# A change to a kernel

A Trainium2 kernel in raw Bass. Each change is traced through the code before it is run; then its result is given, and at the end why.

## The inputs

The reference program's inputs, by name, type and shape:

~~~text
L0_attn_hidden_states: float32 [8, 512, 128]
L0_attn_Wq: float32 [128, 128]
L0_attn_Wk: float32 [128, 128]
L0_attn_Wv: float32 [128, 128]
L0_attn_conv_q: float32 [128, 4]
L0_attn_conv_k: float32 [128, 4]
L0_attn_conv_v: float32 [128, 4]
L0_attn_Wb: float32 [4, 128]
L0_attn_Wmix: float32 [4, 128]
L0_attn_norm_w: float32 [32]
L0_attn_Wo: float32 [128, 128]
L0_ffn_weight: float32 [128, 128]
L0_ffn_bias: float32 [128]
L1_attn_time_decay: float32 [128]
L1_attn_time_first: float32 [128]
L1_attn_time_mix_k: float32 [1, 1, 128]
L1_attn_time_mix_v: float32 [1, 1, 128]
L1_attn_time_mix_r: float32 [1, 1, 128]
L1_attn_Wk: float32 [128, 128]
L1_attn_Wv: float32 [128, 128]
L1_attn_Wr: float32 [128, 128]
L1_attn_Wo: float32 [128, 128]
L1_ffn_wqkv: float32 [2, 128, 1536]
L1_ffn_q_scale: float32 [2, 64]
L1_ffn_k_scale: float32 [2, 64]
L1_ffn_wo: float32 [2, 512, 128]
L1_ffn_ln_g: float32 [2, 128]
L1_ffn_ln_b: float32 [2, 128]
L1_ffn_w1: float32 [2, 128, 682]
L1_ffn_b1: float32 [2, 682]
L1_ffn_w2: float32 [2, 341, 128]
L1_ffn_b2: float32 [2, 128]
L2_attn_Wqkv: float32 [8, 24]
L2_attn_bqkv: float32 [24]
L2_attn_Wr: float32 [128, 128]
L2_attn_br: float32 [128]
L2_ffn_g1: float32 [128]
L2_ffn_g2: float32 [128]
L2_ffn_w_down: float32 [128, 64]
L2_ffn_wq: float32 [64, 64]
L2_ffn_wk: float32 [64, 64]
L2_ffn_wv: float32 [64, 64]
L2_ffn_w_up: float32 [64, 128]
L2_ffn_router_w: float32 [128, 8]
L2_ffn_w1: float32 [8, 128, 256]
L2_ffn_w2: float32 [8, 256, 128]
L2_ffn_w3: float32 [8, 128, 256]
L3_attn_wq: float32 [128, 128]
L3_attn_wk: float32 [128, 128]
L3_attn_wv: float32 [128, 128]
L3_attn_wo: float32 [128, 128]
L3_ffn_w_gate: float32 [352, 128]
L3_ffn_w_up: float32 [352, 128]
L3_ffn_w_down: float32 [128, 352]
~~~

## The kernel

This version passes the check below. Parts that the changes do not touch are left out, as marked.

~~~python
from contextlib import ExitStack
import concourse.bass as bass
from concourse import mybir
F32 = mybir.dt.float32
U32 = mybir.dt.uint32
BF16 = mybir.dt.bfloat16
ALU = mybir.AluOpType
ACT = mybir.ActivationFunctionType
AX = mybir.AxisListType.X
NSEQ, S, D = 8, 512, 128
PAIR = 2
NIT = NSEQ // PAIR
NT = S // 128
LN_EPS = 1e-5
MASKED = -1e30
class Steps:
    def __init__(self, eng, sem):
        self.eng, self.sem, self.n = eng, sem, 0
    def __call__(self, ins):
        self.n += 1
        return ins.then_inc(self.sem, 1)
    def settle(self):
        self.eng.wait_ge(self.sem, self.n)
# ... lines 24 to 26 left out
    def __init__(self, nc):
        self.nc, self.live = nc, []
    def take(self, prefix, names):
        if len(self.live) == 2:
            self.live.pop(0).close()
        ctx = ExitStack()
        self.live.append(ctx)
        return semaphores(self.nc, ctx, prefix, names)
# ... lines 35 to 46 left out
    def sb(name, shape, dt=F32):
        return ctx.enter_context(nc.sbuf_tensor(name, shape, dt))
# ... lines 49 to 51 left out
    b.xn = sb("x_norm", [128, PAIR, NT, D])
# ... lines 53 to 59 left out
    b.ident = sb("ident", [128, 128])
# ... lines 61 to 69 left out
    def keep(dst, pattern, base, part, compare=ALU.is_ge, fill=0.0):
        own(pool.affine_select(out=dst, in_=dst, compare_op=compare, fill=fill, base=base,
                               pattern=pattern, channel_multiplier=part))
# ... lines 73 to 96 left out
LN_SEMS = " pre_var pre_rstd xn_ready xT_psum xT_ready y_ready post_var post_rstd dve_own act_own pool_own "
# ... lines 98 to 102 left out
def row_stats(dve, step, b, p, src, eps=LN_EPS):
# ... lines 104 to 110 left out
def pre_norm(dve, step, b, s, x=None):
# ... lines 112 to 120 left out
def post_norm(dve, step, b, s, y, x=None):
# ... lines 122 to 142 left out
def transpose_x(pe, b, ready, done, src, bank):
    for p in range(PAIR):
        pe.wait_ge(ready, p + 1)
        for j in range(NT):
            last = pe.transpose(bank[p][:, j * 128:(j + 1) * 128], src[:, p, j, :], b.ident[:])
        last.then_inc(done, 1)
def copy_xT(act, b, s, bank, dst=None):
# ... lines 150 to 161 left out
def l0_attn(nc, b, w, before):
    with ExitStack() as ctx:
        def sb(name, shape):
            return ctx.enter_context(nc.sbuf_tensor("l0a_" + name, shape, F32))
# ... lines 166 to 199 left out
        def rows(g, n=1):
# ... lines 201 to 203 left out
        def spread(x):
            return x.unsqueeze(2).to_broadcast([128, x.shape[1], HD32])
        block = ctx.enter_context(nc.Block(no_gpsimd_drain=True))
# ... lines 207 to 245 left out
            step = Steps(dve, s["dve_own"])
# ... lines 247 to 449 left out
        def _(pe):
# ... lines 451 to 474 left out
            for n in range(PAIR * NT):
                p, j = n // NT, n % NT
                for h in range(H4):
                    for g in range(4):
                        keys = fT[rows(h), p, 1, j * 128 + 32 * g:j * 128 + 32 * g + 32]
# ... lines 480 to 491 left out
            for p in range(PAIR):
                if p:
                    pe.wait_ge(s["d_read"], H4)
                for j in range(NT):
                    for h in range(H4):
                        ins = pe.matmul(n_bank[p][h][:, tokens(j)], fT[rows(h), p, 1, tokens(j)],
# ... lines 498 to 518 left out
            def products(p):
                for j in range(NT):
                    for h in range(H4):
                        ins = pe.matmul(qk_bank[h][:, tokens(j)], fT[rows(h), p, 1, tokens(j)],
# ... lines 523 to 529 left out
            def solved(turn):
# ... lines 531 to 536 left out
                for i in range(8):
                    for level, g in now:
                        part, col, lhs, src, done = levels[level]
# ... lines 540 to 561 left out
            for j in range(NT):
# ... lines 563 to 569 left out
                for p in range(PAIR):
                    if j:
                        pe.wait_ge(s["un_ready"], nth(j - 1, p))
                    if j + 1 < NT:
                        pe.matmul(st_bank[p][:, 0:128], tok[:, p, 0, t], fresh(j, p), start=j == 0, stop=True,
                                  skip_group_check=True).then_inc(s["state_psum"], 1)
# ... lines 576 to 582 left out
                for p in range(PAIR):
                    if j:
                        pe.wait_ge(s["o_read"], nth(j - 1, p))
                        pe.matmul(o_bank[p][:, 0:128], fT[:, p, 0, t], state[:, p, (j - 1) % 2], start=True, stop=True,
                                  skip_group_check=True)
# ... lines 588 to 602 left out
SIGN, MAGNITUDE, EXPONENT = 0x80000000, 0x7FFFFFFF, 0x7F800000
class Quantizer:
    def __init__(self, block, top, floor, unit, signed):
        self.block, self.top, self.floor, self.unit, self.signed = block, top, floor, unit, signed
    def __call__(self, dve, step, src, dst, am, inv, v, pw, t, r):
        def blocks(a):
            return a.rearrange("p (n k) -> p n k", k=self.block)
        def spread(a):
            return a.unsqueeze(2).to_broadcast([a.shape[0], a.shape[1], self.block])
        rows, n = src.shape
        magic = 1.5 * 2.0 ** 23 * self.unit
        step(dve.tensor_reduce(am, blocks(src), AX, ALU.max, apply_absolute_value=True))
        step.settle()
        step(dve.tensor_scalar(am, am, 1.0 / self.top, self.floor, ALU.mult, ALU.max))
        step.settle()
        step(dve.reciprocal(inv, am))
        step.settle()
        step(dve.tensor_tensor(blocks(v), blocks(src), spread(inv), ALU.mult))
        step.settle()
        step(dve.tensor_scalar(pw.bitcast(U32), v.bitcast(U32), EXPONENT, None, ALU.bitwise_and))
        if not self.signed:
            step(dve.tensor_scalar(t.bitcast(U32), v.bitcast(U32), MAGNITUDE, None, ALU.bitwise_and))
        step.settle()
        if not self.signed:
            step(dve.tensor_scalar(pw, pw, 1.0, magic, ALU.max, ALU.mult))
            step.settle()
            step(dve.scalar_tensor_tensor(r, t, 1.0 - 2.0 ** -24, pw, ALU.mult, ALU.add))
            step.settle()
            step(dve.tensor_tensor(r, r, pw, ALU.subtract))
            step.settle()
            step(dve.scalar_tensor_tensor(r.bitcast(U32), v.bitcast(U32), SIGN, r.bitcast(U32),
                                          ALU.bitwise_and, ALU.bitwise_or))
            step.settle()
            return dve.tensor_tensor(blocks(dst), blocks(r), spread(am), ALU.mult)
        w = v
        step(dve.tensor_scalar(pw, pw, 1.0, None, ALU.max))
        step.settle()
        step(dve.scalar_tensor_tensor(r, pw, magic, w, ALU.mult, ALU.add))
        step.settle()
        step(dve.scalar_tensor_tensor(r, pw, magic, r, ALU.mult, ALU.subtract, reverse1=True))
        step.settle()
        step(dve.tensor_tensor(t, r, w, ALU.subtract))
        step.settle()
        step(dve.scalar_tensor_tensor(pw, t, 2.0 / self.unit, pw, ALU.mult, ALU.is_equal))
        step.settle()
        step(dve.tensor_tensor(t, t, pw, ALU.mult))
        step.settle()
        step(dve.scalar_tensor_tensor(r, t, -2.0, r, ALU.mult, ALU.add))
        step.settle()
# ... lines 652 to 657 stand in the diff
    return w
def l0_ffn(nc, b, w, before):
    with ExitStack() as ctx:
        def sb(name, shape):
            return ctx.enter_context(nc.sbuf_tensor("l0f_" + name, shape, F32))
        am, inv = sb("am", [128, PAIR, S // 32]), sb("inv", [128, PAIR, S // 32])
        scratch = [sb(f"q{k}", [128, PAIR, S]) for k in range(4)]
        xq = sb("xq", [128, PAIR, NT, D])
        bank = [ctx.enter_context(nc.psum_tensor(f"l0f_T{p}", [128, 512], F32)) for p in range(PAIR)]
        y = [ctx.enter_context(nc.psum_tensor(f"l0f_y{p}", [128, 512], F32)) for p in range(PAIR)]
        s = b.sems.take("l0f", LN_SEMS + "xq_ready")
        block = ctx.enter_context(nc.Block(no_gpsimd_drain=True))
        @block.sync
        def _(sync):
            for sem in before:
                sync.sem_clear(sem)
# ... lines 674 to 678 left out
        def _(dve):
            step = Steps(dve, s["dve_own"])
            pre_norm(dve, step, b, s)
            for p in range(PAIR):
                dve.wait_ge(s["xn_ready"], p + 1)
                FP6(dve, step, b.xn[:, p].rearrange("p j d -> p (j d)"), xq[:, p].rearrange("p j d -> p (j d)"),
                    am[:, p, :], inv[:, p, :], *[x[:, p, :] for x in scratch]).then_inc(s["xq_ready"], 1)
# ... lines 686 to 690 left out
        def _(pe):
            transpose_x(pe, b, s["xq_ready"], s["xT_psum"], xq, bank)
            for p in range(PAIR):
                pe.wait_ge(s["xT_ready"], p + 1)
# ... lines 695 to 709 left out
def l1_attn(nc, b, w, before):
    with ExitStack() as ctx:
        def sb(name, shape):
            return ctx.enter_context(nc.sbuf_tensor("l1a_" + name, shape, F32))
        def bank(name):
            return [ctx.enter_context(nc.psum_tensor(f"l1a_{name}{p}", [128, 512], F32)) for p in range(PAIR)]
# ... lines 716 to 721 left out
        s = b.sems.take("l1a", LN_SEMS + "xk_ready xv_ready xr_ready k_ready v_ready r_ready "
                 "exp_k_ready exp_uk_ready exp_r_ready rwkv_ready")
        block = ctx.enter_context(nc.Block(no_gpsimd_drain=True))
        @block.sync
        def _(sync):
            for sem in before:
                sync.sem_clear(sem)
# ... lines 729 to 734 left out
        def _(dve):
            step = Steps(dve, s["dve_own"])
# ... lines 737 to 739 left out
            for p in range(PAIR):
# ... lines 741 to 744 left out
                for c, mix, ready in (("k", w["mk"], s["xk_ready"]), ("v", w["mv"], s["xv_ready"]), ("r", w["mr"], s["xr_ready"])):
                    dve.scalar_tensor_tensor(mixed[c][:, p, :], dx[:, p, :], mix[:, 0:1], last_x,
                                             ALU.mult, ALU.add).then_inc(ready, 1)
# ... lines 748 to 770 left out
        def _(act):
            copy_xT(act, b, s, y)
            for p in range(PAIR):
                act.wait_ge(s["k_ready"], p + 1)
# ... lines 775 to 779 left out
        def _(pe):
            transpose_x(pe, b, s["xn_ready"], s["xT_psum"], b.xn, y)
            for p in range(PAIR):
                for c, wc, ps, got, ready in (("k", w["wk"], k_ps, s["xk_ready"], s["k_ready"]),
# ... lines 784 to 786 left out
                    pe.matmul(ps[p][:, :], wc[:], mixed[c][:, p, :], start=True, stop=True).then_inc(ready, 1)
# ... lines 788 to 795 left out
INNER = H8 * HD64
HIDDEN = int(D * 4 * 2 / 3)
HID_ROWS = [(c, min(128, HIDDEN - c)) for c in range(0, HIDDEN, 128)]
CHUNKS = INNER // 128
# ... lines 800 to 802 left out
def l1_ffn_weights(nc, ctx, b, a):
# ... lines 804 to 808 left out
    w.neg_low = ctx.enter_context(nc.sbuf_tensor("l1f_neg_low", [128, 128], BF16))
    w.sel = ctx.enter_context(nc.sbuf_tensor("l1f_sel", [2 * H8, H8, 128], BF16))
    return w
def l1_ffn_constants(pool, own, w):
    def keep(dst, pattern, base, part, compare=ALU.is_ge, fill=0.0):
        own.settle()
        if len(pattern) > 1 and len(dst.shape) == 2:
            dst = dst.rearrange("p (a b) -> p a b", a=pattern[0][1])
        own(pool.affine_select(out=dst, in_=dst, compare_op=compare, fill=fill, base=base,
                               pattern=pattern, channel_multiplier=part))
    for m in (*w.neg_q, *w.neg_k, w.neg_low, w.sel):
        own(pool.memset(m[:], 0.0))
    def band(m, block):
        keep(m[:], [[1, 128]], 64 * block, -1, fill=MASKED)
        keep(m[:], [[-1, 128]], 64 - 64 * block, 1, fill=MASKED)
    band(w.neg_low, 1)
    for first, m in enumerate(w.neg_q):
        band(m, 0)
        if first:
# ... lines 828 to 838 stand in the diff
class LayerWeights:
    def __init__(self, nc, ctx, w):
        def sb(name, shape):
            return ctx.enter_context(nc.sbuf_tensor("l1f_" + name, shape, F32))
        self.dram = w.dram
        self.qkv, self.wo = sb("qkv", [128, 3 * INNER]), sb("wo", [128, CHUNKS, D])
        self.qk_scale = sb("qk_scale", [128, 4, HD64])
        self.tables = sb("tables", [128, 4, NT, HD64])
        self.w1, self.w2 = sb("w1", [128, 2 * HIDDEN]), sb("w2", [128, len(HID_ROWS), D])
        self.b1, self.b2 = sb("b1", [128, 2, len(HID_ROWS)]), sb("b2", [1, D])
        self.ln = sb("ln", [128, 2])
    def load_attention(self, sync, d, done):
# ... lines 851 to 854 left out
        for dst, src in moves:
            sync.dma_start(dst, src).then_inc(done, 16)
        return 16 * len(moves)
    def load_mlp(self, sync, d, done):
        g, n = self.dram, "L1_ffn_"
        moves = [(self.w1[:], g[n + "w1"][d]), (self.b2[:], g[n + "b2"][d]), (self.ln[:], g[n + "ln"][d])]
        for i, (c, rows) in enumerate(HID_ROWS):
# ... lines 862 to 865 left out
        for dst, src in moves:
            sync.dma_start(dst, src).then_inc(done, 16)
# ... lines 868 to 876 left out
def shifted_copy(act, b, s, p, hT, src):
    act.activation(hT[0:64, p, :], src[0:64, 0:S], ACT.Copy)
    act.activation(hT[64:128, p, 1:S], src[64:128, 0:S - 1], ACT.Copy).then_inc(s["hT_ready"], 1)
def l1_ffn_attention(nc, b, w, lw, d, before):
    with ExitStack() as ctx:
        def sb(name, shape, dt=F32):
            return ctx.enter_context(nc.sbuf_tensor(f"l1t{d}_" + name, shape, dt))
        def banks(name, n):
            return [ctx.enter_context(nc.psum_tensor(f"l1t{d}_{name}{p}", [128, 512], F32)) for p in range(n)]
# ... lines 886 to 891 left out
        v, v_low = sb("v", [128, PAIR, NT, H8, AUG64]), sb("v_low", [128, PAIR, NT, H8, AUG64])
        m = sb("m", [128, PAIR, H8])
        shift, shiftT = sb("shift", [128, PAIR, 2 * H8], BF16), sb("shiftT", [2 * H8, PAIR, 128], BF16)
# ... lines 895 to 897 left out
        ring, s_bank, o_bank = banks("ring", 4), banks("score", 2), banks("o", 2)
        y = ring[0:2]
        s = b.sems.take(f"l1t{d}", LN_SEMS + "weights mlp_weights h_zero hT_ready q_psum v_psum x_copied v_ready "
# ... lines 901 to 903 left out
        tiles = [(j, p) for j in range(NT) for p in range(PAIR)]
        T = len(tiles)
# ... lines 906 to 917 left out
        def read(what, n):
            if what.startswith("max"):
                return s["max_ready"], 2 * n + int(what[3:]) + 1
            name, value = {"q": ("x_copied", 2 * n + 1), "k": ("x_copied", 2 * n + 2), "v": ("v_ready", n + 1),
                           "qT": ("q_ready", n + 1), "kT": ("k_ready", n + 1), "shift": ("shiftT_ready", n + 1),
                           "o": ("oT_ready", n + 1), "y": ("tile_added", n + 1)}[what]
            return s[name], value
        block = ctx.enter_context(nc.Block(no_gpsimd_drain=True))
        @block.sync
        def _(sync):
            for sem in before:
                sync.sem_clear(sem)
            if d == 0:
                lw.load_attention(sync, d, s["weights"])
            else:
                sync.sem_inc(s["weights"], ATT_LOADS)
            lw.load_mlp(sync, d, s["mlp_weights"])
            for n, (j, p) in enumerate(tiles):
# ... lines 936 to 944 stand in the diff
        def _(pool):
            if d == 0:
                pow_rstd(pool, b, s)
            own = Steps(pool, s["pool_own"])
# ... lines 949 to 955 stand in the diff
        @block.vector
        def _(dve):
            step = Steps(dve, s["dve_own"])
            dve.memset(hT[64:128, :, 0:1], 0.0).then_inc(s["h_zero"], 1)
            if d == 0:
                pre_norm(dve, step, b, s)
            dve.wait_ge(s["weights"], ATT_LOADS)
            dve.tensor_tensor(tab[:], lw.tables[:], lw.qk_scale[:].unsqueeze(2).to_broadcast([128, 4, NT, HD64]),
                              ALU.mult).then_inc(s["tables_ready"], 1)
            dve.wait_ge(s["tables_ready"], 1)
            def rotate(n):
# ... lines 967 to 970 left out
                step(dve.tensor_tensor(rot[:, n % 2].rearrange("t c (h e) -> t c h e", h=H8),
                                       x[:].rearrange("t c (h e) -> t c h e", h=H8),
                                       tab[:, 0:4:2, j, :].unsqueeze(2).to_broadcast([128, 2, H8, HD64]), ALU.mult))
# ... lines 974 to 992 left out
            def maxima(n):
# ... lines 994 to 996 left out
                for u in range(2):
                    dve.wait_ge(s["m_bank_ready"], 2 * n + u + 1)
                    dve.tensor_reduce(m[:, p, 4 * u:4 * u + 4], bank_of(f"max{u}", n)[:, :].rearrange("q (c k) -> q c k", c=4),
                                      AX, ALU.max).then_inc(s["max_ready"], 1)
# ... lines 1001 to 1003 left out
                dve.scalar_tensor_tensor(shift[:, p, H8:], m[:, p, :], -1.0, shift[:, p, 0:H8], ALU.mult,
                                         ALU.subtract).then_inc(s["shift_ready"], 1)
            def finish(n):
# ... lines 1007 to 1017 left out
                for u in range(2):
                    ins = dve.tensor_tensor(heads[:, u], sums[u][:, :, 0:HD64],
                                            rec[:, 4 * u:4 * u + 4].unsqueeze(2).to_broadcast([128, 4, HD64]), ALU.mult)
                ins.then_inc(s["o_norm"], 1)
# ... lines 1022 to 1047 left out
        def _(act):
# ... lines 1049 to 1070 left out
            def turned_qk(n):
                j, p = tiles[n]
                qT, kT = (bank_of(what, n)[:, :].rearrange("f (c t) -> f c t", c=CHUNKS) for what in ("qT", "kT"))
                keys = slice(64 + j * 128, 64 + (j + 1) * 128)
# ... lines 1075 to 1121 left out
        def _(pe):
            if d == 0:
                transpose_x(pe, b, s["xn_ready"], s["xT_psum"], b.xn, y)
            else:
                for p in range(PAIR):
                    for j in range(NT):
                        last = pe.transpose(y[p][:, j * 128:(j + 1) * 128], b.xn[:, p, j, :], b.ident[:])
                    last.then_inc(s["xT_psum"], 1)
            pe.wait_ge(s["weights"], ATT_LOADS)
            pe.wait_ge(s["hT_ready"], PAIR)
            def take(what, n):
                i = place[what, n]
                if i >= 4:
                    sem, value = read(*takers[i - 4])
                    pe.wait_ge(sem, value)
                return bank_of(what, n)
# ... lines 1138 to 1151 left out
            def maxima(n):
# ... lines 1153 to 1159 left out
                for c in range(CHUNKS):
                    for u in range(2):
                        rows = slice(64 * u, 64 * u + 64)
                        for blk in range(2):
                            queries = slice(64 * blk, 64 * blk + 64)
# ... lines 1165 to 1181 left out
            def output(n):
                p, bank = tiles[n][1], take("y", n)
                pe.wait_ge(s["oT_ready"], n + 1)
                for c in range(CHUNKS):
                    last = pe.matmul(bank[:, 0:D], oT[:, p, c, :], lw.wo[:, c, :], start=c == 0, stop=c == CHUNKS - 1)
                last.then_inc(s["tile_psum"], 1)
            def values(n):
# ... lines 1189 to 1192 left out
                pe.wait_ge(s["v_low_ready"], v_low_done(n))
                for u in range(2):
                    use = 2 * n + u
                    pe.wait_ge(s["p_ready"], use + 1)
                    for c in range(CHUNKS):
                        for blk in range(2):
                            at = 128 * c + 64 * blk
                            last = pe.matmul(o_bank[u][64 * blk:64 * blk + 64, c * AUG64:(c + 1) * AUG64],
                                             P[:, use % 4, at:at + 64], (v if blk else v_low)[:, p, j, 2 * c + u, :],
                                             start=c == 0, stop=True, skip_group_check=True)
# ... lines 1203 to 1240 stand in the diff
                    project(n + 3, "qk")
                values(n)
                if n + 1 < T:
# ... lines 1244 to 1249 stand in the diff
                    output(n - 1)
                if n + 1 < T:
                    turn_shift(n + 1)
            turn_output(T - 1)
            output(T - 1)
        return s.values()
def l1_ffn_mlp(nc, b, lw, d, before):
    with ExitStack() as ctx:
        def sb(name, shape):
            return ctx.enter_context(nc.sbuf_tensor(f"l1m{d}_" + name, shape, F32))
        def banks(name):
            return [ctx.enter_context(nc.psum_tensor(f"l1m{d}_{name}{p}", [128, 512], F32)) for p in range(2)]
# ... lines 1262 to 1265 left out
        s = b.sems.take(f"l1m{d}", LN_SEMS + "next_weights h_zero hT_ready h_psum h_var h_rstd hn_ready hnT_psum "
# ... lines 1267 to 1269 left out
        block = ctx.enter_context(nc.Block(no_gpsimd_drain=True))
        @block.sync
        def _(sync):
            for sem in before:
                sync.sem_clear(sem)
# ... lines 1275 to 1285 left out
        def _(dve):
            step = Steps(dve, s["dve_own"])
# ... lines 1288 to 1302 left out
            for p in range(PAIR):
                dve.wait_ge(s["y_ready"], p + 1)
                xn = b.xn[:, p].rearrange("t j d -> t (j d)")
                dst = b.yn[:, p].rearrange("t j d -> t (j d)") if last_layer else xn
# ... lines 1307 to 1311 left out
        def _(act):
            act.wait_ge(s["h_zero"], 1)
            for p in range(PAIR):
                act.wait_ge(s["xT_psum"], p + 1)
# ... lines 1316 to 1360 left out
class Attention16:
# ... lines 1362 to 1366 left out
    def __init__(self, nc, ctx, b, s, name, hd, strict):
        self.b, self.s, self.hd, self.strict = b, s, hd, strict
        self.scale = float(hd) ** -0.5
        self.rows, self.W = H16 * hd, hd + 1
        def sb(n, shape, dt=F32):
            return ctx.enter_context(nc.sbuf_tensor(f"{name}_{n}", shape, dt))
        def bank(n):
            return ctx.enter_context(nc.psum_tensor(f"{name}_bank_{n}", [128, 512], F32))
        self.tiles = [(j, p) for j in self.ORDER for p in range(PAIR)]
        self.nth = {tile: n for n, tile in enumerate(self.tiles)}
        n_tiles = len(self.tiles)
        self.q, self.k = sb("q_head", [128, PAIR, 4, S]), sb("k_head", [128, PAIR, 4 if strict else 1, S])
        self.vh = sb("v_head", [128, PAIR, NT, H16, self.W])
        if strict:
            self.suffix = sb("suffix", [128, PAIR, NT, H16, self.W])
            self.acc = sb("acc", [128, PAIR, H16, self.W])
            self.e = sb("e", [128, n_tiles, H16])
        self.wide = sb("neg_wide", [128, S])
        self.masked = sb("masked", [128, 4, S], BF16)
        self.m, self.shift = sb("m", [128, n_tiles, H16]), sb("shift", [128, n_tiles, H16])
        self.shiftT = sb("shiftT", [H16, n_tiles, 128])
        self.P = sb("P", [128, self.P_RING, 4, 128])
        self.sums = sb("sums", [128, PAIR, 4, 128])
        self.rec = sb("rec", [128, PAIR, H16])
        self.o = sb("o", [128, PAIR, H16, hd])
        self.oT = sb("oT", [self.rows, PAIR, S])
        self.s_bank = [bank(f"score{i}") for i in range(self.BANKS)]
        self.ring = [bank(f"ring{i}") for i in range(self.RING)]
        self.o_bank = bank("o")
        self.y = (self.s_bank[2], self.s_bank[0])
        self.count()
    def count(self):
        self.steps = [(n, kt) for n, (j, _) in enumerate(self.tiles) for kt in range(j + 1)]
        self.first = [self.steps.index((n, 0)) for n in range(len(self.tiles))] + [len(self.steps)]
# ... lines 1401 to 1451 left out
    def groups(self, h):
# ... lines 1453 to 1458 left out
    def claim(self, pe, kind, key):
        slot = self.slot[kind, key]
        if slot >= self.RING:
            sem, value = self.freed[slot - self.RING]
# ... lines 1463 to 1478 left out
    def pe_max_piece(self, pe, i, view, r, done):
# ... lines 1480 to 1482 left out
        if r < hb * (j + 1):
            c, kt = r // (j + 1), r % (j + 1)
            rows, keys = slice(32 * g, 32 * g + 32), slice(kt * 128, (kt + 1) * 128)
            ins = pe.matmul(view[:, c, keys], self.q[rows, p, u + c, j * 128:(j + 1) * 128],
# ... lines 1487 to 1507 left out
        keys, queries = slice(kt * 128, (kt + 1) * 128), slice(j * 128, (j + 1) * 128)
# ... lines 1509 to 1618 left out
        own = Steps(pool, self.s["pool_own"])
# ... lines 1620 to 1669 left out
        def spread(x, c):
            return x.unsqueeze(2).to_broadcast([128, H16, c])
# ... lines 1672 to 1700 left out
    def act_queries(self, act, p, src, head, bias=None):
# ... lines 1702 to 1711 left out
        src = self.bank_of("suffix", i)[:, 0:len(places) * H16 * self.W].rearrange("t (j c) -> t j c", j=len(places))
        dst = self.suffix[:, i - 1, 1:] if i else self.suffix[:, :, 0]
# ... lines 1714 to 1773 left out
        at = Attention16(nc, ctx, b, s, "l2a", 8, strict=True)
        x_ps, k_ps, q_ps = at.ring[0:2], (at.ring[2], at.s_bank[0]), (at.ring[3], at.s_bank[1])
        block = ctx.enter_context(nc.Block(no_gpsimd_drain=True))
# ... lines 1777 to 1789 left out
            step = Steps(dve, s["dve_own"])
# ... lines 1791 to 1861 left out
        at = Attention16(nc, ctx, b, s, "l2r", 4, strict=False)
        def sb(name, shape):
            return ctx.enter_context(nc.sbuf_tensor("l2r_" + name, shape, F32))
# ... lines 1865 to 1867 left out
        block = ctx.enter_context(nc.Block(no_gpsimd_drain=True))
# ... lines 1869 to 1883 left out
            step = Steps(dve, s["dve_own"])
# ... lines 1885 to 1908 left out
            def keep(p):
                dve.wait_ge(s["y_ready"], p + 1)
                xn = b.xn[:, p].rearrange("t j d -> t (j d)")
                step(dve.tensor_tensor(xn, xn, at.y[p][:, :], ALU.add))
# ... lines 1913 to 1955 left out
        def sb(name, shape):
            return ctx.enter_context(nc.sbuf_tensor("l2e_" + name, shape, F32))
# ... lines 1958 to 1961 left out
        top, prob, chosen, gate = (sb(x, [128, PAIR, NT, E]) for x in ("top", "prob", "chosen", "gate"))
        best, total = sb("best", [128, PAIR, NT]), sb("total", [128, PAIR, NT])
        above, same = sb("above", [128, PAIR, NT, E, E]), sb("same", [128, PAIR, NT, E, E])
        first = sb("first", [128, E, E])
        w1, w3, w2 = (sb(x, [128, RING, F_EXP]) for x in ("w1", "w3", "w2"))
        silu, hid = sb("silu", [128, 2, S]), sb("hid", [128, PAIR, 2, S])
# ... lines 1968 to 1971 left out
        block = ctx.enter_context(nc.Block(no_gpsimd_drain=True))
# ... lines 1973 to 1996 left out
            step = Steps(dve, s["dve_own"])
# ... lines 1998 to 2079 left out
            def down(n):
                e, p = experts[n]
                pe.wait_ge(s["hid_ready"], 2 * n + 2)
                if n >= 2:
                    pe.wait_ge(s["y_ready"], n - 1)
                for j in range(NT):
                    for c in range(2):
                        last = pe.matmul(out[n % 2][:, j * D:(j + 1) * D], hid[:, p, c, j * 128:(j + 1) * 128],
                                         w2[:, e % RING, c * D:(c + 1) * D], start=c == 0, stop=c == 1)
                last.then_inc(s["out_ready"], 1)
# ... lines 2090 to 2111 left out
def l3_attn(nc, b, w, before):
    with ExitStack() as ctx:
        def sb(name, shape):
            return ctx.enter_context(nc.sbuf_tensor("l3a_" + name, shape, F32))
# ... lines 2116 to 2121 left out
        at = sb("scores", [128, 2, 4, 4, 128])
# ... lines 2123 to 2133 left out
        tiles = [(j, p) for j in range(NT) for p in range(PAIR)]
        T = len(tiles)
# ... lines 2136 to 2138 left out
        block = ctx.enter_context(nc.Block(no_gpsimd_drain=True))
# ... lines 2140 to 2156 left out
            step = Steps(dve, s["dve_own"])
# ... lines 2158 to 2267 left out
        def _(pe):
# ... lines 2269 to 2291 left out
            def scores(n):
                j, p = tiles[n]
                t = slice(j * 128, (j + 1) * 128)
                if n:
                    pe.wait_ge(s["a_masked"], 2 * n)
                    pe.wait_ge(s["a_copied"], 2 * n)
                    filler(FILL)
                if j == 0:
                    pe.wait_ge(s["q_turned"], p + 1)
                    pe.wait_ge(s["k_mapped"], p + 1)
                for u in range(4):
                    for g in range(4):
                        rows = slice(32 * g, 32 * g + 32)
                        ins = pe.matmul(ring[g][:, u * 128:(u + 1) * 128], k[rows, p, t], qm[rows, p, u, t],
                                        start=u == 0, stop=True, skip_group_check=True)
                        if u == 3:
                            ins.then_inc(s["a_ready"], 1)
# ... lines 2309 to 2315 left out
            def turn(n):
# ... lines 2317 to 2319 left out
                pe.transpose(out_ps[:, TURN], o[:, tiles[n][1]].rearrange("t h e -> t (h e)"),
                             b.ident[:]).then_inc(s["oT_psum"], 1)
# ... lines 2322 to 2333 left out
            def update(n):
# ... lines 2335 to 2340 left out
                pe.matmul(state_ps[:, 256 * p:256 * p + H16 * AUG8], kt[:, p, j * 128:(j + 1) * 128],
                          v[:, p, j].rearrange("t h e -> t (h e)"), start=n == 0, stop=True,
                          skip_group_check=True).then_inc(s["state_psum"], 1)
# ... lines 2344 to 2358 left out
            pe.wait_ge(s["xT_ready"], PAIR)
# ... lines 2360 to 2379 left out
I_FFN = 352
I_ROWS = [(c, min(128, I_FFN - c)) for c in range(0, I_FFN, 128)]
def l3_ffn_weights(nc, ctx, b, a):
    return {name: ctx.enter_context(nc.sbuf_tensor("l3f_" + name, shape, F32))
            for name, shape in (("gT", [128, I_FFN]), ("uT", [128, I_FFN]), ("dT", [128, 3, D]))}
def l3_ffn(nc, b, w, before):
    with ExitStack() as ctx:
        def sb(name, shape):
            return ctx.enter_context(nc.sbuf_tensor("l3f_" + name, shape, F32))
        def bank(name, n=PAIR):
# ... lines 2390 to 2402 stand in the diff
            for sem in before:
                sync.sem_clear(sem)
        @block.gpsimd
        def _(pool):
            pow_rstd(pool, b, s)
# ... lines 2408 to 2429 stand in the diff
            copy_xT(act, b, s, t_ps)
            def copy_h(n):
                j, p = tiles[n]
                act.wait_ge(s["hT_psum"], n + 1)
# ... lines 2434 to 2475 stand in the diff
    (l0_ffn_weights, l0_ffn),
    (l1_attn_weights, l1_attn),
    (l1_ffn_weights, l1_ffn),
    (l2_attn_weights, l2_attn),
    (l2_ffn_weights, l2_ffn),
    (l3_attn_weights, l3_attn),
    (l3_ffn_weights, l3_ffn),
]
def prepare(nc, b, a, s, weights, x_first):
    l0a, l0f, l1a, l1f, l3f = weights[0], weights[1], weights[2], weights[3], weights[7]
    with ExitStack() as tmp:
        def tb(name, shape):
            return tmp.enter_context(nc.sbuf_tensor("prep_" + name, shape, F32))
        def bank(name):
            return tmp.enter_context(nc.psum_tensor("prep_" + name, [128, 512], F32))
        six, down = tb("six", [128, 128]), tb("down", [128, I_FFN])
        wide = tb("wide", [128, 6, 128])
        six_q, down_q, wide_q = tb("six_q", [128, 128]), tb("down_q", [128, I_FFN]), tb("wide_q", [128, 6, 128])
        am, inv = tb("am", [128, 48]), tb("inv", [128, 48])
        scratch = [tb(f"q{k}", [128, 768]) for k in range(4)]
        six_ps, g_ps, u_ps, d_ps = (bank(x) for x in ("six_ps", "g_ps", "u_ps", "d_ps"))
        block = tmp.enter_context(nc.Block(no_gpsimd_drain=True))
        @block.sync
        def _(sync):
            for p in range(PAIR):
                sync.dma_start(b.x_in[:, p], x_first[:, p]).then_inc(s["x_loaded"], 16)
            for dst, src in b.moves:
                sync.dma_start(dst, src).then_inc(s["loaded"], 16)
# ... lines 2504 to 2515 left out
        def _(act):
# ... lines 2517 to 2521 left out
            act.dma_start(down[:], a["L3_ffn_w_down"]).then_inc(s["down_loaded"], 16)
# ... lines 2523 to 2532 left out
        def _(dve):
            step = Steps(dve, s["dve_own"])
# ... lines 2535 to 2540 left out
            FP4(dve, step, wide[:].rearrange("p k d -> p (k d)"), wide_q[:].rearrange("p k d -> p (k d)"), am[:], inv[:],
                *[x[:] for x in scratch]).then_inc(s["quantized"], 1)
# ... lines 2543 to 2569 left out
def layout(inputs, np):
# ... lines 2571 to 2597 left out
    half = np.arange(0, HD64, 2, dtype=f32)
# ... lines 2599 to 2616 left out
    own, one_row = row // 8 % 4 == turn, row % 32 == 8 * ((turn + 1) % 4)
# ... lines 2618 to 2643 left out
        b.sems = SemPool(nc)
# ... lines 2645 to 2685 left out
~~~

## The check

Each version is built for the chip and then run in the instruction-level simulator with its race detector on. The run must end, and the outputs must be finite and agree with the reference within bounds. A version can fail by a data race, a semaphore race, a deadlock, NaN or inf, wrong values, a read of memory that it has not written, or a refusal by the build. The simulator fills memory that was never written with NaN and refuses most reads of bytes that still belong to an earlier tile. The race detector takes semaphore waits and drains, with what follows from them, as order. Queue order serves between TensorE's matmuls and transposes, except in the row-tile case below; on another engine it does not order a compute instruction's write after an earlier compute instruction's read, whatever the distance. It also counts as data races, when nothing orders them, two engines on one PSUM bank and 32-partition quadrant, reads included; two matmuls from different row tiles of one tiling mode into one bank and quadrant; and two Pool instructions in which different Q7 cores both read or both write the same 16 partitions, the cores being counted from each operand's start partition. A wait on an engine's compute instruction covers its earlier compute instructions. Most reads of SBUF or PSUM bytes last written under another tensor's name are refused, padding included.

## Change 1, to the kernel above

~~~diff
--- before.py
+++ after.py
@@ -652,6 +652,50 @@
         return dve.tensor_tensor(blocks(dst), blocks(r), spread(am), ALU.mult)
 FP6 = Quantizer(32, 7.5, 1e-30, 1.0 / 8, signed=True)
 FP4 = Quantizer(16, 6.0, 1e-12, 1.0 / 2, signed=False)
+class Turns:
+    def __init__(self, eng, sem, n):
+        self.eng, self.steps, self.done = eng, Steps(eng, sem), [0] * n
+    def wait(self, i):
+        if self.done[i]:
+            self.eng.wait_ge(self.steps.sem, self.done[i])
+    def __call__(self, i, ins):
+        self.steps(ins)
+        self.done[i] = self.steps.n
+def fp4_in_turns(dve, turns, jobs, ready):
+    block, unit = 16, 1.0 / 2
+    magic = 1.5 * 2.0 ** 23 * unit
+    def blocks(a):
+        return a.rearrange("p (n k) -> p n k", k=block)
+    def spread(a):
+        return a.unsqueeze(2).to_broadcast([a.shape[0], a.shape[1], block])
+    jobs = list(enumerate(jobs))
+    for i, (src, dst, am, inv, v, pw, r) in jobs:
+        turns.wait(i)
+        turns(i, dve.tensor_reduce(am, blocks(src), AX, ALU.max, apply_absolute_value=True))
+    for i, (src, dst, am, inv, v, pw, r) in jobs:
+        turns.wait(i)
+        turns(i, dve.tensor_scalar(am, am, 1.0 / 6.0, 1e-12, ALU.mult, ALU.max))
+    for i, (src, dst, am, inv, v, pw, r) in jobs:
+        turns.wait(i)
+        turns(i, dve.reciprocal(inv, am))
+    for i, (src, dst, am, inv, v, pw, r) in jobs:
+        turns.wait(i)
+        turns(i, dve.tensor_tensor(blocks(v), blocks(src), spread(inv), ALU.mult))
+    for i, (src, dst, am, inv, v, pw, r) in jobs:
+        turns.wait(i)
+        turns(i, dve.tensor_scalar(pw.bitcast(U32), v.bitcast(U32), EXPONENT, None, ALU.bitwise_and))
+    for i, (src, dst, am, inv, v, pw, r) in jobs:
+        turns.wait(i)
+        turns(i, dve.tensor_scalar(pw, pw, 1.0, magic, ALU.max, ALU.mult))
+    for i, (src, dst, am, inv, v, pw, r) in jobs:
+        turns.wait(i)
+        turns(i, dve.scalar_tensor_tensor(r, v, 1.0 - 2.0 ** -24, pw, ALU.mult, ALU.add))
+    for i, (src, dst, am, inv, v, pw, r) in jobs:
+        turns.wait(i)
+        turns(i, dve.tensor_tensor(r, r, pw, ALU.subtract))
+    for i, (src, dst, am, inv, v, pw, r) in jobs:
+        turns.wait(i)
+        dve.tensor_tensor(blocks(dst), blocks(r), spread(am), ALU.mult).then_inc(ready, 1)
 def l0_ffn_weights(nc, ctx, b, a):
     w = {"wT": ctx.enter_context(nc.sbuf_tensor("l0f_wT", [128, 128], F32))}
     w.update(load(nc, ctx, b, "l0f", {"bias": ([1, D], a["L0_ffn_bias"])}))
@@ -828,11 +872,16 @@
             keep(m[:], [[1, 128]], -64, 0, fill=MASKED)
         own.settle()
         own(pool.tensor_copy(m[64:128, :], w.neg_low[64:128, :]))
+    own.settle()
+    own(pool.memset(w.neg_low[:], 0.0))
+    keep(w.neg_low[:, 0:64], [[-1, 64]], -64, 1, fill=MASKED)
     for first, m in enumerate(w.neg_k):
-        keep(m[:], [[0, 2], [-1, 64]], 0, 1, fill=MASKED)
-        keep(m[:], [[0, 2], [1, 64]], 64, -1, fill=MASKED)
-        if first:
-            keep(m[:, 0:64], [[0, 64]], -64, 1, fill=MASKED)
+        keep(m[:, 64:128], [[-1, 64]], 0, 1, fill=MASKED)
+        keep(m[:, 64:128], [[1, 64]], 64, -1, fill=MASKED)
+        keep(m[:, 0:64], [[1, 64]], 0, -1, fill=MASKED)
+        if not first:
+            own.settle()
+            own(pool.tensor_copy(m[64:128, 0:64], w.neg_low[64:128, 0:64]))
     keep(w.sel[:], [[-1, H8], [0, 128]], 0, 1, ALU.not_equal, 1.0)
     keep(w.sel[:], [[-1, H8], [0, 128]], -H8, 1, ALU.not_equal, 1.0)
     own.settle()
@@ -936,9 +985,9 @@
                 sync.wait_ge(s["v_ready"], n + 1)
                 if n:
                     sync.wait_ge(s["v_low_ready"], v_low_done(n - 1))
-                sync.dma_start(v_low[64:128, p, j], v[0:64, p, j]).then_inc(s["v_low_ready"], 16)
+                sync.dma_start(v_low[0:64, p, j], v[0:64, p, j]).then_inc(s["v_low_ready"], 16)
                 if j:
-                    sync.dma_start(v_low[0:64, p, j], v[64:128, p, j - 1]).then_inc(s["v_low_ready"], 16)
+                    sync.dma_start(v_low[64:128, p, j], v[64:128, p, j - 1]).then_inc(s["v_low_ready"], 16)
             sync.wait_ge(s["v_low_ready"], v_low_done(T - 1))
             sync.wait_ge(s["mlp_weights"], MLP_LOADS)
         @block.gpsimd
@@ -949,7 +998,9 @@
             own(pool.memset(v[:], 1.0))
             own(pool.memset(k[:, :, :, 0:64], 0.0))
             own(pool.memset(k_bf[:, :, :, 0:64], 0.0))
-            own(pool.memset(v_low[0:64, :, 0], 0.0))
+            own.settle()
+            own(pool.memset(v_low[64:128, :, 0], 0.0))
+            own.settle()
             for n in range(T):
                 pool.wait_ge(s["ss_ready"], n + 1)
                 pool.tensor_tensor(ss[:, n % 2], ss[:, n % 2], b.neghalf[:, 0:2 * H8], ALU.pow).then_inc(s["rn_ready"], 1)
@@ -1203,38 +1254,41 @@
                     last.then_inc(s["pv_done"], 1)
             def scores(n):
                 j, p = tiles[n]
-                pe.wait_ge(s["q_ready"], n + 1)
-                pe.wait_ge(s["k_ready"], n + 1)
-                pe.wait_ge(s["shiftT_ready"], n + 1)
                 if n:
                     pe.wait_ge(s["p_ready"], 2 * n)
                 for u in range(2):
                     pe.matmul(s_bank[u][:, :].rearrange("k (c q) -> k c q", c=CHUNKS), b.ident_bf[:],
                               w.neg_k[j == 0][:].unsqueeze(1).to_broadcast([128, CHUNKS, 128]),
                               start=True, stop=True, skip_group_check=True)
+                pe.wait_ge(s["q_ready"], n + 1)
+                pe.wait_ge(s["k_ready"], n + 1)
+                for c in range(CHUNKS):
+                    at = 128 * c
+                    for half, here, keys, queries in ((0, 0, j * 128 + 64, slice(0, 128)), (1, 0, j * 128, slice(0, 64)),
+                                                      (1, 64, j * 128 + 128, slice(64, 128))):
+                        for u in range(2):
+                            rows = slice(64 * u, 64 * u + 64)
+                            pe.matmul(s_bank[u][64 * half:64 * half + 64, at + here:at + queries.stop],
+                                      k[rows, p, c, keys:keys + 64], q[rows, n % 2, c, queries], start=False, stop=True,
+                                      skip_group_check=True)
+            def subtract(n):
+                p = tiles[n][1]
+                pe.wait_ge(s["shiftT_ready"], n + 1)
                 for u in range(2):
                     for c in range(CHUNKS):
-                        pe.matmul(s_bank[u][:, c * 128:(c + 1) * 128], w.sel[:, 4 * u + c, :], shiftT[:, p, :],
-                                  start=False, stop=True, skip_group_check=True)
-                for c in range(CHUNKS):
-                    for blk in range(2):
-                        keys, at = j * 128 + 64 * blk, 128 * c + 64 * blk
-                        for u in range(2):
-                            rows = slice(64 * u, 64 * u + 64)
-                            last = pe.matmul(s_bank[u][:, at:at + 64], k[rows, p, c, keys:keys + 128],
-                                             q[rows, n % 2, c, 64 * blk:64 * blk + 64], start=False, stop=True,
-                                             skip_group_check=True)
-                            if (c, blk) == (CHUNKS - 1, 1):
-                                last.then_inc(s["s_ready"], 1)
+                        last = pe.matmul(s_bank[u][:, c * 128:(c + 1) * 128], w.sel[:, 4 * u + c, :], shiftT[:, p, :],
+                                         start=False, stop=True, skip_group_check=True)
+                    last.then_inc(s["s_ready"], 1)
             project(0)
             project(1)
             turn_qk(0)
             pe.wait_ge(s["pool_own"], 4)
             maxima(0)
             project(2)
+            scores(0)
             turn_shift(0)
             for n in range(T):
-                scores(n)
+                subtract(n)
                 if n + 1 < T:
                     turn_qk(n + 1)
                 if n + 3 < T:
@@ -1244,6 +1298,8 @@
                     maxima(n + 1)
                 if n + 3 < T:
                     project(n + 3, "v")
+                if n + 1 < T:
+                    scores(n + 1)
                 if n:
                     turn_output(n - 1)
                 if n:
@@ -2390,13 +2446,14 @@
             return [ctx.enter_context(nc.psum_tensor(f"l3f_{name}{p}", [128, 512], F32)) for p in range(n)]
         am, inv = sb("am", [128, PAIR, S // 16]), sb("inv", [128, PAIR, S // 16])
         ham, hinv = sb("ham", [128, PAIR, I_FFN // 16]), sb("hinv", [128, PAIR, I_FFN // 16])
-        scratch = [sb(f"q{k}", [128, PAIR, S]) for k in range(4)]
+        scratch = [sb(f"q{k}", [128, PAIR, S]) for k in range(3)]
         xq = sb("xq", [128, PAIR, NT, D])
         silu, h, hq = (sb(x, [128, PAIR, I_FFN]) for x in ("silu", "h", "hq"))
         hT = sb("hT", [128, PAIR, 3, 128])
         g_ps, u_ps, y, t_ps = bank("g"), bank("u"), bank("y"), bank("t")
-        s = b.sems.take("l3f", LN_SEMS + "xq_ready gate_ready up_ready silu_ready hq_ready hT_psum hT_ready")
+        s = b.sems.take("l3f", LN_SEMS + "xq_ready gate_ready up_ready silu_ready h_ready hq_ready hT_psum hT_ready quant_own")
         tiles = [(j, p) for j in range(NT) for p in range(PAIR)]
+        groups = ((0,), (1, 2), (3, 4), (5, 6), (7,))
         block = ctx.enter_context(nc.Block(no_gpsimd_drain=True))
         @block.sync
         def _(sync):
@@ -2408,22 +2465,32 @@
             pow_rstd(pool, b, s, post=True)
         @block.vector
         def _(dve):
-            step = Steps(dve, s["dve_own"])
+            step, quant = Steps(dve, s["dve_own"]), Steps(dve, s["quant_own"])
             pre_norm(dve, step, b, s)
             for p in range(PAIR):
                 dve.wait_ge(s["xn_ready"], p + 1)
-                FP4(dve, step, b.xn[:, p].rearrange("p j d -> p (j d)"), xq[:, p].rearrange("p j d -> p (j d)"),
-                    am[:, p, :], inv[:, p, :], *[x[:, p, :] for x in scratch]).then_inc(s["xq_ready"], 1)
-            for n, (j, p) in enumerate(tiles):
-                dve.wait_ge(s["silu_ready"], n + 1)
-                dve.wait_ge(s["up_ready"], n + 1)
-                if n >= PAIR:
-                    dve.wait_ge(s["hq_ready"], n + 1 - PAIR)
-                    dve.wait_ge(s["hT_psum"], n + 1 - PAIR)
-                step(dve.tensor_tensor(h[:, p, :], silu[:, p, :], u_ps[p][:, 0:I_FFN], ALU.mult))
-                step.settle()
-                FP4(dve, step, h[:, p, :], hq[:, p, :], ham[:, p, :], hinv[:, p, :],
-                    *[x[:, p, 0:I_FFN] for x in scratch]).then_inc(s["hq_ready"], 1)
+                turns = Turns(dve, s["quant_own"], 1)
+                turns.steps.n = quant.n
+                fp4_in_turns(dve, turns, [(b.xn[:, p].rearrange("p j d -> p (j d)"), xq[:, p].rearrange("p j d -> p (j d)"),
+                                           am[:, p, :], inv[:, p, :], *[x[:, p, :] for x in scratch])], s["xq_ready"])
+                quant.n = turns.steps.n
+            for members in groups:
+                for n in members:
+                    p = tiles[n][1]
+                    dve.wait_ge(s["silu_ready"], n + 1)
+                    dve.wait_ge(s["up_ready"], n + 1)
+                    if n >= PAIR:
+                        dve.wait_ge(s["hq_ready"], n + 1 - PAIR)
+                    dve.tensor_tensor(h[:, p, :], silu[:, p, :], u_ps[p][:, 0:I_FFN], ALU.mult).then_inc(s["h_ready"], 1)
+                if members[0] >= PAIR:
+                    dve.wait_ge(s["hT_psum"], members[-1] + 1 - PAIR)
+                dve.wait_ge(s["h_ready"], members[-1] + 1)
+                turns = Turns(dve, s["quant_own"], len(members))
+                turns.steps.n = quant.n
+                fp4_in_turns(dve, turns, [(h[:, p, :], hq[:, p, :], ham[:, p, :], hinv[:, p, :],
+                                           *[x[:, p, 0:I_FFN] for x in scratch])
+                                          for p in (tiles[n][1] for n in members)], s["hq_ready"])
+                quant.n = turns.steps.n
             post_norm(dve, step, b, s, y)
         @block.scalar
         def _(act):
@@ -2434,42 +2501,65 @@
                 act.activation(hT[:, p, 0:2, :], t_ps[p][:, 0:256], ACT.Copy)
                 act.activation(hT[0:I_ROWS[2][1], p, 2, :], t_ps[p][0:I_ROWS[2][1], 256:384],
                                ACT.Copy).then_inc(s["hT_ready"], 1)
-            for n, (j, p) in enumerate(tiles):
+            def gate(n):
+                p = tiles[n][1]
                 act.wait_ge(s["gate_ready"], n + 1)
+                if n >= PAIR:
+                    act.wait_ge(s["h_ready"], n + 1 - PAIR)
                 act.activation(silu[:, p, :], g_ps[p][:, 0:I_FFN], ACT.Silu).then_inc(s["silu_ready"], 1)
-                if n >= 1:
-                    copy_h(n - 1)
-            copy_h(len(tiles) - 1)
+            gate(0)
+            for k, members in enumerate(groups):
+                for n in groups[k + 1] if k + 1 < len(groups) else ():
+                    gate(n)
+                for n in members:
+                    copy_h(n)
         @block.tensor
         def _(pe):
-            transpose_x(pe, b, s["xq_ready"], s["xT_psum"], xq, t_ps)
-            pe.wait_ge(s["xT_ready"], PAIR)
+            def turn_x(p):
+                pe.wait_ge(s["xq_ready"], p + 1)
+                for j in range(NT):
+                    last = pe.transpose(t_ps[p][:, j * 128:(j + 1) * 128], xq[:, p, j, :], b.ident[:])
+                last.then_inc(s["xT_psum"], 1)
             def gate_up(n):
                 j, p = tiles[n]
-                if n >= PAIR:
+                if j == 0:
+                    pe.wait_ge(s["xT_ready"], p + 1)
+                else:
                     pe.wait_ge(s["silu_ready"], n + 1 - PAIR)
                 pe.matmul(g_ps[p][:, 0:I_FFN], b.xT[:, p, j * 128:(j + 1) * 128], w["gT"][:],
                           start=True, stop=True).then_inc(s["gate_ready"], 1)
-                if n >= PAIR:
-                    pe.wait_ge(s["hq_ready"], n + 1 - PAIR)
+                if j:
+                    pe.wait_ge(s["h_ready"], n + 1 - PAIR)
                 pe.matmul(u_ps[p][:, 0:I_FFN], b.xT[:, p, j * 128:(j + 1) * 128], w["uT"][:],
                           start=True, stop=True).then_inc(s["up_ready"], 1)
-            gate_up(0)
-            for n, (j, p) in enumerate(tiles):
-                if n + 1 < len(tiles):
-                    gate_up(n + 1)
+            def turn_h(n):
+                p = tiles[n][1]
                 pe.wait_ge(s["hq_ready"], n + 1)
-                if n >= PAIR:
+                if n < PAIR:
+                    pe.wait_ge(s["xT_ready"], n + 1)
+                else:
                     pe.wait_ge(s["hT_ready"], n + 1 - PAIR)
                 for k, (c, rows) in enumerate(I_ROWS):
                     last = pe.transpose(t_ps[p][0:rows, k * 128:(k + 1) * 128], hq[:, p, c:c + rows], b.ident[:])
                 last.then_inc(s["hT_psum"], 1)
+            def down(n):
+                j, p = tiles[n]
                 pe.wait_ge(s["hT_ready"], n + 1)
                 for k, (c, rows) in enumerate(I_ROWS):
                     last = pe.matmul(y[p][:, j * D:(j + 1) * D], hT[0:rows, p, k, :], w["dT"][0:rows, k, :],
                                      start=k == 0, stop=k == 2)
                 if j == NT - 1:
                     last.then_inc(s["y_ready"], 1)
+            turn_x(0)
+            gate_up(0)
+            turn_x(1)
+            for k, members in enumerate(groups):
+                for n in groups[k + 1] if k + 1 < len(groups) else ():
+                    gate_up(n)
+                for n in members:
+                    turn_h(n)
+                for n in members:
+                    down(n)
         return s.values()
 ALL_LAYERS = [
     (l0_attn_weights, l0_attn),
~~~

### Trace

1. Hunks in order.
   - Quantizer: adds `Turns` and `fp4_in_turns`, an interleaved FP4 on signed `v`, with no `t`.
   - l1 constants: rebuilds `w.neg_k`, with `w.neg_low` reused as a source.
   - sync: the halves of `v_low` are swapped.
   - pool: the zeroed half of `v_low` is now 64:128, with settles.
   - PE `scores`: mask and key products come first, and a new `subtract` holds the `sel` products and `s_ready`. The main loop calls `scores(n + 1)` early.
   - l3_ffn: three scratch buffers, new semaphores `h_ready` and `quant_own`, and `groups = ((0,), (1, 2), (3, 4), (5, 6), (7,))`. DVE, ACT and PE are reordered by group.

2. Does the signed FP4 keep its values? `pw` is masked with 0x7F800000, so its sign is gone, and it then becomes magic times max(1, 2^e). The constant 1.5 * 2^23 * unit keeps `pw` plus or minus a small `v` in one binade, so negative values round like positive ones. The factor 1 - 2^-24 shrinks the magnitude on both sides. Only the sign of zero can change, which is harmless.

3. New l1 key layout. `k` has a pad of 64. Half 0 reads from column j*128+64, tokens 0..63 of the tile, for queries 0..127. Half 1 reads column j*128 (the previous 64 tokens) for queries 0..63, and j*128+128 (tokens 64..127) for queries 64..127. `v_low[0:64]` takes `v[0:64, p, j]` and `v_low[64:128]` takes `v[64:128, p, j - 1]`. This matches the rows of P for blk 0, and `v` matches for blk 1.

4. Masks. Columns 0:64 keep q - k >= 0, so partitions 64 and above are fully masked, right for j == 0 (`neg_k[1]`). For `neg_k[0]` the copy brings `neg_low[64:128, 0:64]`, kept where part - 64 - q >= 0: distance at most 64. Columns 64:128 keep 0 <= part - q' <= 64, the same window. Each keep settles first, and the tensor_copy has its own settle. Whether `neg_low` is read again in `maxima` is in lines left out.

5. `v_low` at j == 0: partitions 64:128 come from the Pool memset, 0:64 from the DMA. The fourth `own` still precedes `pe.wait_ge(s["pool_own"], 4)`, since a settle adds no count. The memset's new start at partition 64 is separated from its neighbours by settles.

6. PSUM in `scores`. The start=True identity product covers all 512 columns and 128 partitions of `s_bank[u]` and sets the bits; key products and then `sel` products add. For one u, all key products use rows 64u..64u+63, one row tile; the other u has another bank. The overwrite for n+1 waits `p_ready >= 2(n+1)`, after both exps of tile n. `values(n)` already waited for those, so no cycle appears. `shiftT[:, p]` is read in `subtract(n)`, which now raises `s_ready`, so that signal covers the key products too.

7. l3_ffn x part. For p = 0 and p = 1 the scratch slices are `x[:, p, :]`, disjoint. Each step waits for `done[i]`. The final product raises `xq_ready`. Tile 0's reuse of `q*[:, 0]` follows `silu_ready >= 1`, from gate_up(0), which waited `xT_ready >= 1`, which follows turn_x(0) and `xq_ready >= 1`. Tile 1 goes likewise with 2. Closed.

8. Group (0,): `h[:, 0]` is written, `h_ready` is 1, and FP4 writes `hq[:, 0]`, raising `hq_ready` to 1. PE turn_h(0) then may read `hq[:, 0]` in three transposes and raise `hT_psum` to 1.

9. Group (1, 2): tile 1 is p = 1, tile 2 is p = 0. Tile 2 waits `silu_ready >= 3`, `up_ready >= 3` and `hq_ready >= 1`, and writes `h[:, 0]`. That is safe, because `hq_ready` 1 covers DVE's earlier reads of `h[:, 0]`, `ham` and scratch. The job then ends with `dve.tensor_tensor(blocks(dst), ...)` into `hq[:, 0]`. Is this ordered after turn_h(0)'s read? The guard is `if members[0] >= PAIR:`. Here members[0] = 1, so `dve.wait_ge(s["hT_psum"], 1)` is not issued, though member 2 needs it. The removed code had `if n >= PAIR: ... dve.wait_ge(s["hT_psum"], n + 1 - PAIR)`, which did wait for 1 at n = 2.

10. Could another wait supply that order? PE issues gate_up(0), turn_x(1), then for k = 0 gate_up(1), gate_up(2), turn_h(0), down(0). `up_ready` 3 and `gate_ready` 3 come from gate_up(2), before turn_h(0). ACT issues gate(0), gate(1), gate(2), copy_h(0), so `silu_ready` 3 also precedes anything that depends on turn_h(0). `h_ready` 3, `quant_own` and `hq_ready` 1 are DVE's own signals. None implies `hT_psum` 1. The read by PE of `hq[:, 0]` and the DVE write of `hq[:, 0]` for tile 2 are unordered. The Trainium skill's architecture overview says that engines run independently and synchronise only by semaphores, so nothing else orders them.

11. Later groups: (3, 4) waits `hT_psum >= 3`, (5, 6) waits 5, (7,) waits 6. Each covers its members. PE reaches turn_h(2) after gate_up(4), which needs `h_ready` 3 and `silu_ready` 3, both already available; no cycle. `u_ps` is guarded by `h_ready`, `g_ps` by `silu_ready`, and `silu` by ACT's `h_ready` wait. turn_h(0) and turn_h(1) wait `xT_ready` before writing `t_ps`.

12. hT: copy_h(2) waits `hT_psum` 3, from turn_h(2), which is issued after down(0). copy_h(3) follows turn_h(3), after down(1). TensorE matmuls complete in program order, so these reads are over.

13. Weighing: the l1 work closes on the printed lines. The l3 group (1, 2) lacks its `hT_psum` wait, and the race on `hq[:, 0]` holds whatever the timing, since a detector that counts only waits and drains, with what follows from them, finds no path. The values may well come out right, because the nine quantizing steps give PE time; the detector should still report it. The forecast is a data race in l3_ffn.

Verdict before the run: it fails with a data race (chance of passing: 4 in 100).

### Result

The version failed with a data race.

~~~text
RaceCondition: Single-core race (core 0)
WRITE(l3f_hq) without proper synchronization with prior op READ(l3f_hq) which is PE instruction #4935, but this WRITE is only synchronized with PE instructions through #4934.
Prior Instruction I-12489 :  PE Matmult wait:S[l3f_xT_ready]>=1 out=[dt.float32@l3f_t0_set:[[512, 128], [1, 128]]] in=[dt.float32@ident_set:[[128, 128], [1, 128]], dt.float32@l3f_hq_set:[[704, 128], [1, 128]]] start_tensor_calc=True stop_tensor_calc=True is_transpose=True tile_size=(128, 128) tile_position=(0, 0) 
Current Instruction I-12264 : DVE TensorTensor wait:S[l3f_quant_own]>=40 out=[dt.float32@l3f_hq_set:[[704, 128], [1, 352]]] in=[dt.float32@l3f_q2_set:[[1024, 128], [1, 352]], dt.float32@l3f_ham_set:[[44, 128], [1, 22], [0, 16]]] op=AluOpType.mult  update:S[l3f_hq_ready]++1
~~~

## Trying a fix

Step 9 found this fault. The write waiting `quant_own` >= 40 is tile 2's last product into `l3f_hq`; PE #4935, waiting `xT_ready` >= 1, is turn_h(0)'s first transpose. The order stops at #4934. The guard must test the group's last member.

~~~diff
--- before.py
+++ after.py
@@ -2483,5 +2483,5 @@
                         dve.wait_ge(s["hq_ready"], n + 1 - PAIR)
                     dve.tensor_tensor(h[:, p, :], silu[:, p, :], u_ps[p][:, 0:I_FFN], ALU.mult).then_inc(s["h_ready"], 1)
-                if members[0] >= PAIR:
+                if members[-1] >= PAIR:
                     dve.wait_ge(s["hT_psum"], members[-1] + 1 - PAIR)
                 dve.wait_ge(s["h_ready"], members[-1] + 1)
~~~

Group (1, 2) now waits `hT_psum` >= 1 before quantizing; turn_h(0) raises it after its three reads. PE gets there without that group's `hq_ready`, and `h_ready` 3 is raised before the wait, so no cycle appears. Group (0,) still waits for nothing, and later counts stay the same. The remaining risk is a fault hidden behind this one, such as wrong values through `w.neg_low` or an order that rests on lines left out. Chance of passing: 88 in 100.

The patched version passed the check.

The pass confirms the guard on `members[-1]`: group (1, 2) now waits `hT_psum` >= 1 and no cycle appeared; the patched version was not run on a chip. It cures the fault. The wait stands before all the quantizing steps, though only the last product needs it, so both tiles give up overlap with `turn_h(0)`. "Group (0,) still waits for nothing" holds only for `hT_psum`: it waits for `silu_ready`, `up_ready` and `h_ready`.

## Why change 1 failed

The deciding rule is that a cross-engine overwrite after a read needs a semaphore path. It comes from the check, and the Trainium skill's architecture overview calls unsynchronised concurrent access a real hazard. Before the change each tile waited for its own count, so n = 2 asked for 1. A chip is thus exposed too, though the intervening DVE steps may usually hide it (not run).

The trace in hindsight. The forecast was right. Step 9 decided it, and step 10 closed the other paths, since neither `up_ready` 3 nor `silu_ready` 3 depends on `turn_h(0)`. Recounted, the later waits of 3, 5 and 6 in step 11 hold, as do the mask and `v_low` geometry in steps 3 to 5. The patched version retains the new l1 code, the `h_ready` scheme and those group waits, which settles for the simulator the doubts closed in steps 3 to 8, 11 and 12. Step 4 left any use of `neg_low` in `maxima` to left-out lines, and step 6's claim that `p_ready` follows both exps also rests on left-out ACT lines; the pass shows no fault there.

To carry over. When per-tile work is batched into groups over double-buffered slots, evaluate each reuse wait for every member. A guard on the first member misses a group that straddles the first reuse, here tiles 1 and 2 with `PAIR` = 2.
